# Subset statistics pre-summed on GpSimd ahead of the TensorE group averages, and a reordered start of the input loads

A Trainium2 kernel in raw Bass, reviewed for correctness before it was run.

## The reference

~~~python
import numpy as np
import jax
import jax.numpy as jnp
def _softmax(x, axis=-1):
    return jax.nn.softmax(x, axis=axis)
def _gelu(x):
    return jax.nn.gelu(x, approximate=True)
def _silu(x):
    return jax.nn.silu(x)
def _sigmoid(x):
    return jax.nn.sigmoid(x)
def _layernorm(x, axis=-1, eps=1e-05):
    m = jnp.mean(x, axis=axis, keepdims=True)
    v = jnp.var(x, axis=axis, keepdims=True)
    return (x - m) / jnp.sqrt(v + eps)
def _scatter_add(tgt, idx, src, axis=0):
    return tgt.at[idx].add(src)
def _segment_sum(src, seg, n):
    return jax.ops.segment_sum(src, seg, n)
kernel_name = 'mk_conv_preact_d1_conv_nchw1024_r2_cbe761'
def setup_inputs(seed: int=0):
    np.random.seed(seed)
    _w = jnp.asarray
    def _rec_inputs():
        import jax
        import jax.numpy as jnp
        _gk = jax.random.key(seed)
        x = -8.268e-05 + 0.9999 * jax.random.normal(jax.random.fold_in(_gk, 1), (32, 512, 28, 28), jnp.float32)
        return x
    x = _rec_inputs()
    def _L0_conv_setup():
        import jax, jax.numpy as jnp
        import numpy as np
        GROUPS = 4
        WEIGHT_LEVELS = 16
        ACT_LEVELS = 16
        BN_EPS = 1e-05
        def ste_round(v):
            return v + jax.lax.stop_gradient(jnp.round(v) - v)
        key = jax.random.key(seed)
        k_x, k_w = jax.random.split(key)
        B, C, H, W = (32, 512, 28, 28)
        Cg = C // GROUPS
        x = jax.random.normal(k_x, (B, C, H, W), dtype=jnp.float32)
        weight = jax.random.normal(k_w, (C, Cg), dtype=jnp.float32) * 0.05
        return {'x': x, 'weight': weight, 'lW': jnp.float32(-0.15), 'uW': jnp.float32(0.15), 'lA': jnp.float32(-2.0), 'uA': jnp.float32(2.0), 'gamma': jnp.ones((C,), jnp.float32), 'beta': jnp.zeros((C,), jnp.float32), 'running_mean': jnp.zeros((C,), jnp.float32), 'running_var': jnp.ones((C,), jnp.float32)}
    _L0_conv_all = _L0_conv_setup()
    _L0_conv_in = {k: v for k, v in _L0_conv_all.items() if k in ('weight', 'lW', 'uW', 'lA', 'uA', 'gamma', 'beta', 'running_mean', 'running_var')}
    del _L0_conv_all
    return {'x': x, 'L0_conv_weight': _L0_conv_in['weight'], 'L0_conv_lW': _L0_conv_in['lW'], 'L0_conv_uW': _L0_conv_in['uW'], 'L0_conv_lA': _L0_conv_in['lA'], 'L0_conv_uA': _L0_conv_in['uA'], 'L0_conv_gamma': _L0_conv_in['gamma'], 'L0_conv_beta': _L0_conv_in['beta'], 'L0_conv_running_mean': _L0_conv_in['running_mean'], 'L0_conv_running_var': _L0_conv_in['running_var']}
def reference(x, L0_conv_weight, L0_conv_lW, L0_conv_uW, L0_conv_lA, L0_conv_uA, L0_conv_gamma, L0_conv_beta, L0_conv_running_mean, L0_conv_running_var):
    import jax
    import jax.numpy as jnp
    def _L0_conv_ref(x, weight, lW, uW, lA, uA, gamma, beta, running_mean, running_var):
        import jax, jax.numpy as jnp
        import numpy as np
        GROUPS = 4
        WEIGHT_LEVELS = 16
        ACT_LEVELS = 16
        BN_EPS = 1e-05
        def ste_round(v):
            return v + jax.lax.stop_gradient(jnp.round(v) - v)
        B, C, H, W = x.shape
        G = GROUPS
        Cg = C // G
        identity = x
        perm = jnp.concatenate([jnp.arange(1, G), jnp.arange(1)])
        xg = x.reshape(B, G, Cg, H, W)[:, perm]
        xa = jnp.clip((xg - lA) / (uA - lA), 0.0, 1.0)
        xa = ste_round(xa * (ACT_LEVELS - 1)) / (ACT_LEVELS - 1)
        wq = jnp.clip((weight - lW) / (uW - lW), 0.0, 1.0)
        wq = ste_round(wq * (WEIGHT_LEVELS - 1)) / (WEIGHT_LEVELS - 1)
        wq = (wq - 0.5) * 2.0
        wg = wq.reshape(G, Cg, Cg)
        y = jnp.einsum('bgihw,goi->bgohw', xa, wg).reshape(B, C, H, W)
        inv = gamma / jnp.sqrt(running_var + BN_EPS)
        y = y * inv[None, :, None, None] + (beta - running_mean * inv)[None, :, None, None]
        y = jax.nn.relu(y)
        return y + identity
    def _gn(v, G=32, eps=1e-05):
        B_, C_, H_, W_ = v.shape
        g = v.reshape(B_, G, C_ // G, H_, W_)
        m = jnp.mean(g, axis=(2, 3, 4), keepdims=True)
        s = jnp.var(g, axis=(2, 3, 4), keepdims=True)
        return ((g - m) / jnp.sqrt(s + eps)).reshape(v.shape)
    def _ln_c(v, eps=1e-06):
        m = jnp.mean(v, axis=1, keepdims=True)
        s = jnp.var(v, axis=1, keepdims=True)
        return (v - m) / jnp.sqrt(s + eps)
    def _ln_t(v, eps=1e-05):
        m = jnp.mean(v, axis=-1, keepdims=True)
        s = jnp.var(v, axis=-1, keepdims=True)
        return (v - m) / jnp.sqrt(s + eps)
    def _to_tokens(v):
        B_, C_, H_, W_ = v.shape
        return v.reshape(B_, C_, H_ * W_).transpose(0, 2, 1)
    def _from_tokens(t, like):
        B_, C_, H_, W_ = like.shape
        return t.transpose(0, 2, 1).reshape(B_, C_, H_, W_)
    x = x + _L0_conv_ref(_gn(x), L0_conv_weight, L0_conv_lW, L0_conv_uW, L0_conv_lA, L0_conv_uA, L0_conv_gamma, L0_conv_beta, L0_conv_running_mean, L0_conv_running_var)
    return x
_drawn_inputs = setup_inputs
def setup_inputs(seed=0):
    import zlib
    import numpy as np
    out = dict(_drawn_inputs(seed))
    spreads = {'L0_conv_gamma': (1.0, 0.2),
     'L0_conv_beta': (0.0, 0.28),
     'L0_conv_running_mean': (0.0, 0.271),
     'L0_conv_running_var': (1.0, 0.2)}
    factors = {}
    for name, (base, spread) in spreads.items():
        noise = np.random.default_rng([zlib.crc32(name.encode()), seed]).standard_normal(out[name].shape)
        drawn = base * np.exp(spread * noise) if base else spread * noise
        out[name] = jnp.asarray(drawn.astype(out[name].dtype))
    for name, factor in factors.items():
        out[name] = (out[name] * factor).astype(out[name].dtype)
    return out
~~~

## The kernel before

This version passed the check below.

~~~python
from contextlib import ExitStack
import concourse.bass as bass
from concourse import mybir
ALU = mybir.AluOpType
ACT = mybir.ActivationFunctionType
F32 = mybir.dt.float32
BF16 = mybir.dt.bfloat16
I16 = mybir.dt.int16
P = 128
CONV_GROUPS = 4
NORM_GROUPS = 32
NORM_EPS = 1e-5
BN_EPS = 1e-5
LEVELS = 16
TOP = float(LEVELS - 1)
RING = 4
PARTS = 3
AHEAD = 2
DMA = 16
def fused_norm_quantised_conv(nc, x, weight, lW, uW, lA, uA, gamma, beta, running_mean, running_var, out):
    B, C, H, W = x.shape
    G = CONV_GROUPS
    HW = H * W
    HALF = HW // 2
    PER_NORM = C // NORM_GROUPS
    SUBSETS = 4
    COUNT = HW // SUBSETS
    PAIRS = PER_NORM * SUBSETS
    assert C == G * P and B % RING == 0 and HALF <= nc.vector.BN_STATS_FMAX and HALF % 2 == 0
    TRIPS = B // RING
    x_v = x.rearrange("(t j) (g p) h w -> t j p g (h w)", p=P, j=RING)
    out_v = out.rearrange("(t j) (g p) h w -> t j p g (h w)", p=P, j=RING)
    with ExitStack() as ctx:
        def sb(name, shape, dtype):
            return ctx.enter_context(nc.sbuf_tensor(name, shape, dtype))
        def ps(name, shape, dtype):
            return ctx.enter_context(nc.psum_tensor(name, shape, dtype))
        def sem(name):
            return ctx.enter_context(nc.semaphore(name))
        xs = sb("xs", [P, RING, G, HW], F32)
        ys = sb("ys", [P, RING, G, HW], F32)
        levels = sb("levels", [P, 2, G, HW], I16)
        codes = sb("codes", [P, 2, G, HW], BF16)
        stats = sb("stats", [P, 2, G, SUBSETS, 3], F32)
        gmean = sb("gmean", [P, 2, G], F32)
        dev = sb("dev", [P, G, SUBSETS], F32)
        dev2 = sb("dev2", [P, G, SUBSETS], F32)
        std = sb("std", [P, 2, G], F32)
        half_var = sb("half_var", [P, 2, G], F32)
        rough = sb("rough", [P, 2, G], F32)
        newt = sb("newt", [P, 3, G], F32)
        three_halves = sb("three_halves", [P, G], F32)
        rstd = sb("rstd", [P, G], F32)
        mean_rstd = sb("mean_rstd", [P, G], F32)
        q_scale = sb("q_scale", [P, 2, G], F32)
        q_bias = sb("q_bias", [P, 2, G], F32)
        y_scale = sb("y_scale", [P, 2, G], F32)
        y_bias = sb("y_bias", [P, 2, G], F32)
        w_raw = sb("w_raw", [P, G, P], F32)
        w_lev = sb("w_lev", [P, G, P], I16)
        w_rest = sb("w_rest", [P, G, P], F32)
        w_t = sb("w_t", [P, PARTS, G, P], BF16)
        rows = sb("rows", [4 * G, P], F32)
        cols = sb("cols", [P, 4, G], F32)
        bounds = sb("bounds", [P, 4], F32)
        w_rng = sb("w_rng", [P, 3], F32)
        a_rng = sb("a_rng", [P, 4], F32)
        bn = sb("bn", [P, 8, G], F32)
        bias_bn = sb("bias_bn", [P, G], F32)
        floor = sb("floor", [P, G], F32)
        eps = sb("eps", [P, 3], F32)
        ident = sb("ident", [P, P], F32)
        avg = sb("avg", [P, P], F32)
        avg_n = sb("avg_n", [P, P], F32)
        prod = ps("prod", [P, 2, 2, 512], F32)
        mean_ps = ps("mean_ps", [P, 512], F32)
        var_ps = ps("var_ps", [P, 512], F32)
        prep_ps = ps("prep_ps", [P, G, P], F32)
        cols_ps = ps("cols_ps", [P, 512], F32)
        x_loaded = [sem(f"x_loaded{j}") for j in range(RING)]
        stored = [sem(f"stored{j}") for j in range(RING)]
        params_in = sem("params_in")
        weights_in = sem("weights_in")
        consts_done = sem("consts_done")
        eps_done = sem("eps_done")
        cols_done = sem("cols_done")
        bn_std_done = sem("bn_std_done")
        bn_var_in = sem("bn_var_in")
        w_scaled = sem("w_scaled")
        w_turned = sem("w_turned")
        w_ready = sem("w_ready")
        params_ready = sem("params_ready")
        prep_step = sem("prep_step")
        consts_step = sem("consts_step")
        stats_done = sem("stats_done")
        mean_summed = sem("mean_summed")
        mean_ready = sem("mean_ready")
        dev_ready = sem("dev_ready")
        var_summed = sem("var_summed")
        std_ready = sem("std_ready")
        rough_ready = sem("rough_ready")
        coef_ready = sem("coef_ready")
        coef_step = sem("coef_step")
        quantised = sem("quantised")
        capped = sem("capped")
        y_ready = sem("y_ready")
        multiplied = sem("multiplied")
        final = sem("final")
        def over_images(engine, image):
            for j in range(RING):
                image(0, j)
            with engine.Fori(1, TRIPS - 1) as t:
                for j in range(RING):
                    image(t, j)
            for j in range(RING):
                image(TRIPS - 1, j)
        def later(t, j, by):
            return t + (j + by) // RING, (j + by) % RING
        def inside(t, j, by=0):
            return not isinstance(t, int) or 0 <= RING * t + j + by < B
        block = ctx.enter_context(nc.Block())
        @block.sync
        def _(sync):
            sync.dma_start(w_raw[:], weight.rearrange("(g o) i -> o g i", o=P)).then_inc(weights_in, DMA)
            def load(t, j):
                if inside(t, j, -RING):
                    n = RING * t + j
                    sync.wait_ge(quantised, G * (n - RING) + G)
                    sync.wait_ge(y_ready, G * (n - RING) + G)
                sync.dma_start(xs[:, j], x_v[t, j]).then_inc(x_loaded[j], DMA)
            def store(t, j):
                sync.wait_ge(final, G * (RING * t + j) + G)
                sync.dma_start(out_v[t, j], ys[:, j]).then_inc(stored[j], DMA)
            for j in range(RING):
                load(0, j)
            with sync.Fori(0, TRIPS - 1) as t:
                for j in range(RING):
                    load(t + 1, j)
                    store(t, j)
            for j in range(RING):
                store(TRIPS - 1, j)
            for j in range(RING):
                sync.wait_ge(stored[j], DMA * TRIPS)
        @block.scalar
        def _(act):
            for k, scalar in enumerate((lW, uW, lA, uA)):
                act.dma_start(bounds[:, k:k + 1], scalar.to_broadcast([P, 1])).then_inc(params_in, DMA)
            for k, vec in enumerate((gamma, beta, running_mean, running_var)):
                act.dma_start(rows[k * G:k * G + G, :], vec.rearrange("(g p) -> g p", p=P)).then_inc(params_in, DMA)
            act.wait_ge(eps_done, 1)
            act.wait_ge(bn_var_in, 1)
            nc.scalar.activation(bn[:, 0], cols[:, 3], ACT.Sqrt, bias=eps[:, 1:2]).then_inc(bn_std_done, 1)
            def image(t, j):
                n, par = RING * t + j, j % 2
                act.wait_ge(mean_summed, n + 1)
                nc.scalar.activation(gmean[:, par], mean_ps[:, 0:G], ACT.Identity).then_inc(mean_ready, 1)
                act.wait_ge(var_summed, n + 1)
                nc.scalar.activation(half_var[:, par], var_ps[:, 0:G], ACT.Identity, bias=eps[:, 2:3], scale=0.5)
                nc.scalar.activation(std[:, par], var_ps[:, 0:G], ACT.Sqrt, bias=eps[:, 0:1]).then_inc(std_ready, 1)
                act.wait_ge(coef_ready, n + 1)
                if inside(t, j, -2):
                    act.wait_ge(capped, 2 * (n - 2) + 2)
                for g in range(G):
                    src = (g + 1) % G
                    nc.scalar.activation(levels[:, par, g], xs[:, j, src], ACT.Relu,
                                         bias=q_bias[:, par, src:src + 1],
                                         scale=q_scale[:, par, src:src + 1]).then_inc(quantised, 1)
            over_images(act, image)
        @block.gpsimd
        def _(pool):
            step = [0]
            def chained(ins):
                step[0] += 1
                ins.then_inc(consts_step, 1)
                pool.wait_ge(consts_step, step[0])
            nc.gpsimd.memset(eps[:, 0:1], NORM_EPS)
            nc.gpsimd.memset(eps[:, 2:3], 0.5 * NORM_EPS)
            nc.gpsimd.memset(three_halves[:], 1.5)
            nc.gpsimd.memset(eps[:, 1:2], BN_EPS).then_inc(eps_done, 1)
            nc.gpsimd.memset(ident[:], 0.0)
            chained(nc.gpsimd.memset(avg[:], 1.0 / PAIRS))
            nc.gpsimd.affine_select(out=ident[:], in_=ident[:], compare_op=ALU.not_equal, fill=1.0, base=0,
                                    pattern=[[-1, P]], channel_multiplier=1)
            blocks = avg[:].rearrange("p (b c) -> p b c", c=PER_NORM)
            chained(nc.gpsimd.affine_select(out=blocks, in_=blocks, compare_op=ALU.is_ge, fill=0.0, base=0,
                                            pattern=[[-PER_NORM, P // PER_NORM], [0, PER_NORM]], channel_multiplier=1))
            chained(nc.gpsimd.affine_select(out=blocks, in_=blocks, compare_op=ALU.is_ge, fill=0.0, base=PER_NORM - 1,
                                            pattern=[[PER_NORM, P // PER_NORM], [0, PER_NORM]], channel_multiplier=-1))
            nc.gpsimd.tensor_scalar(avg_n[:], avg[:], 1.0 / COUNT, None, ALU.mult).then_inc(consts_done, 1)
            pool.wait_ge(params_ready, 1)
            LINKS = 6
            def linked(t, j, k, ins):
                ins.then_inc(coef_step, 1)
                pool.wait_ge(coef_step, LINKS * (RING * t + j) + k)
            def deviations(t, j):
                par = j % 2
                pool.wait_ge(mean_ready, RING * t + j + 1)
                linked(t, j, 1, nc.gpsimd.tensor_tensor(dev[:], stats[:, par, :, :, 1],
                                                        gmean[:, par].unsqueeze(2).to_broadcast([P, G, SUBSETS]),
                                                        ALU.subtract))
                nc.gpsimd.tensor_tensor(dev2[:], dev[:], dev[:], ALU.mult).then_inc(dev_ready, 1)
            def coefficients(t, j):
                par = j % 2
                pool.wait_ge(rough_ready, RING * t + j + 1)
                linked(t, j, 2, nc.gpsimd.tensor_tensor(newt[:, 0], rough[:, par], rough[:, par], ALU.mult))
                linked(t, j, 3, nc.gpsimd.tensor_tensor(newt[:, 1], newt[:, 0], half_var[:, par], ALU.mult))
                linked(t, j, 4, nc.gpsimd.tensor_tensor(newt[:, 2], three_halves[:], newt[:, 1], ALU.subtract))
                linked(t, j, 5, nc.gpsimd.tensor_tensor(rstd[:], newt[:, 2], rough[:, par], ALU.mult))
                linked(t, j, 6, nc.gpsimd.tensor_tensor(mean_rstd[:], gmean[:, par], rstd[:], ALU.mult))
                nc.gpsimd.tensor_tensor(y_bias[:, par], bias_bn[:], mean_rstd[:], ALU.subtract)
                nc.gpsimd.tensor_scalar(y_scale[:, par], rstd[:], 1.0, None, ALU.add)
                nc.gpsimd.tensor_scalar(q_scale[:, par], rstd[:], a_rng[:, 2:3], None, ALU.mult)
                nc.gpsimd.tensor_scalar(q_bias[:, par], mean_rstd[:], bounds[:, 2:3], a_rng[:, 3:4],
                                        ALU.add, ALU.mult).then_inc(coef_ready, 1)
            def affine(t, j, g):
                par = j % 2
                nc.gpsimd.tensor_scalar(ys[:, j, g], xs[:, j, g], y_scale[:, par, g:g + 1], y_bias[:, par, g:g + 1],
                                        ALU.mult, ALU.add).then_inc(y_ready, 1)
            deviations(0, 0)
            coefficients(0, 0)
            def image(t, j):
                more = inside(t, j, 1)
                pool.wait_ge(coef_ready, RING * t + j + 1)
                if inside(t, j, -RING):
                    pool.wait_ge(stored[j], DMA * t)
                if more:
                    deviations(*later(t, j, 1))
                affine(t, j, 0)
                affine(t, j, 1)
                if more:
                    coefficients(*later(t, j, 1))
                affine(t, j, 2)
                affine(t, j, 3)
            over_images(pool, image)
        @block.vector
        def _(dve):
            step = [0]
            def chained(ins):
                step[0] += 1
                ins.then_inc(prep_step, 1)
                dve.wait_ge(prep_step, step[0])
            dve.wait_ge(params_in, 8 * DMA)
            nc.vector.tensor_tensor(w_rng[:, 0:1], bounds[:, 1:2], bounds[:, 0:1], ALU.subtract)
            chained(nc.vector.tensor_tensor(a_rng[:, 0:1], bounds[:, 3:4], bounds[:, 2:3], ALU.subtract))
            nc.vector.reciprocal(w_rng[:, 1:2], w_rng[:, 0:1])
            chained(nc.vector.reciprocal(a_rng[:, 1:2], a_rng[:, 0:1]))
            nc.vector.tensor_scalar(a_rng[:, 2:3], a_rng[:, 1:2], TOP, None, ALU.mult)
            nc.vector.tensor_scalar(a_rng[:, 3:4], a_rng[:, 1:2], -TOP, None, ALU.mult)
            dve.wait_ge(weights_in, DMA)
            chained(nc.vector.tensor_scalar(w_rest[:], w_raw[:], bounds[:, 0:1], w_rng[:, 1:2], ALU.subtract, ALU.mult))
            chained(nc.vector.tensor_scalar(w_rest[:], w_rest[:], 0.0, 1.0, ALU.max, ALU.min))
            chained(nc.vector.tensor_scalar(w_lev[:], w_rest[:], TOP, None, ALU.mult))
            nc.vector.tensor_scalar(w_rest[:], w_lev[:], 2.0, -TOP, ALU.mult, ALU.add)
            dve.wait_ge(cols_done, 1)
            nc.vector.tensor_copy(cols[:], cols_ps[:, 0:4 * G]).then_inc(bn_var_in, 1)
            dve.wait_ge(bn_std_done, 1)
            nc.vector.reciprocal(bn[:, 1], bn[:, 0])
            chained(nc.vector.tensor_scalar(bn[:, 2], cols[:, 3], eps[:, 1:2], None, ALU.add))
            chained(nc.vector.tensor_tensor(bn[:, 3], bn[:, 1], bn[:, 1], ALU.mult))
            chained(nc.vector.tensor_tensor(bn[:, 3], bn[:, 3], bn[:, 2], ALU.mult))
            chained(nc.vector.tensor_scalar(bn[:, 3], bn[:, 3], -0.5, 1.5, ALU.mult, ALU.add))
            chained(nc.vector.tensor_tensor(bn[:, 4], bn[:, 3], bn[:, 1], ALU.mult))
            chained(nc.vector.tensor_tensor(bn[:, 5], bn[:, 4], cols[:, 0], ALU.mult))
            nc.vector.tensor_scalar(bn[:, 6], bn[:, 5], 1.0 / (TOP * TOP), None, ALU.mult)
            chained(nc.vector.tensor_tensor(bn[:, 7], bn[:, 5], cols[:, 2], ALU.mult))
            nc.vector.tensor_tensor(floor[:], bn[:, 7], cols[:, 1], ALU.subtract)
            nc.vector.tensor_tensor(bias_bn[:], cols[:, 1], bn[:, 7], ALU.subtract).then_inc(params_ready, 1)
            for g in range(G):
                scaled = nc.vector.tensor_scalar(w_raw[:, g], w_rest[:, g], bn[:, 6, g:g + 1], None, ALU.mult)
            scaled.then_inc(w_scaled, 1)
            def weight_parts():
                dve.wait_ge(w_turned, 1)
                chained(nc.vector.tensor_copy(w_t[:, 0], prep_ps[:]))
                chained(nc.vector.tensor_tensor(w_rest[:], prep_ps[:], w_t[:, 0], ALU.subtract))
                chained(nc.vector.tensor_copy(w_t[:, 1], w_rest[:]))
                nc.vector.tensor_tensor(w_t[:, 2], w_rest[:], w_t[:, 1], ALU.subtract).then_inc(w_ready, 1)
            def image_stats(t, j, g):
                if g == 0:
                    dve.wait_ge(x_loaded[j], DMA * t + DMA)
                for h in range(2):
                    two = stats[:, j % 2, g, 2 * h:2 * h + 2].rearrange("p s k -> p (s k)")
                    done = nc.vector.bn_stats(two, xs[:, j, g, h * HALF:(h + 1) * HALF])
                if g == G - 1:
                    done.then_inc(stats_done, 1)
            def rough_rstd(t, j):
                dve.wait_ge(std_ready, RING * t + j + 1)
                nc.vector.reciprocal(rough[:, j % 2], std[:, j % 2]).then_inc(rough_ready, 1)
            def cap(t, j, half):
                two = slice(half * G // 2, (half + 1) * G // 2)
                dve.wait_ge(quantised, G * (RING * t + j) + (half + 1) * G // 2)
                nc.vector.tensor_scalar(codes[:, j % 2, two], levels[:, j % 2, two], TOP, None, ALU.min).then_inc(capped, 1)
            def finish(t, j, g):
                n = RING * t + j
                dve.wait_ge(y_ready, G * n + g + 1)
                dve.wait_ge(multiplied, G * n + g + 1)
                two = ys[:, j, g].rearrange("p (h f) -> p h f", h=2)
                nc.vector.scalar_tensor_tensor(out=two, in0=prod[:, g % 2, :, 0:HALF], scalar=floor[:, g:g + 1],
                                               in1=two, op0=ALU.max, op1=ALU.add).then_inc(final, 1)
            for g in range(G):
                image_stats(0, 0, g)
            weight_parts()
            rough_rstd(0, 0)
            for g in range(G):
                image_stats(0, 1, g)
            def image(t, j):
                more = inside(t, j, AHEAD)
                cap(t, j, 0)
                if more:
                    image_stats(*later(t, j, AHEAD), 0)
                cap(t, j, 1)
                if inside(t, j, 1):
                    rough_rstd(*later(t, j, 1))
                for g in range(G):
                    finish(t, j, g)
                    if more and g + 1 < G:
                        image_stats(*later(t, j, AHEAD), g + 1)
            over_images(dve, image)
        @block.tensor
        def _(pe):
            pe.wait_ge(consts_done, 1)
            pe.wait_ge(params_in, 8 * DMA)
            nc.tensor.transpose(cols_ps[:, 0:4 * G], rows[:], ident[0:4 * G, 0:4 * G]).then_inc(cols_done, 1)
            pe.wait_ge(w_scaled, 1)
            for g in range(G):
                turned = nc.tensor.transpose(prep_ps[:, g], w_raw[:, g], ident[:])
            turned.then_inc(w_turned, 1)
            def sum_means(t, j):
                pe.wait_ge(stats_done, RING * t + j + 1)
                for s in range(SUBSETS):
                    done = nc.tensor.matmul(mean_ps[:, 0:G], avg[:], stats[:, j % 2, :, s, 1],
                                            start=(s == 0), stop=(s == SUBSETS - 1))
                done.then_inc(mean_summed, 1)
            def sum_squares(t, j):
                for s in range(SUBSETS):
                    nc.tensor.matmul(var_ps[:, 0:G], avg_n[:], stats[:, j % 2, :, s, 2], start=(s == 0), stop=False)
                pe.wait_ge(dev_ready, RING * t + j + 1)
                for s in range(SUBSETS):
                    done = nc.tensor.matmul(var_ps[:, 0:G], avg[:], dev2[:, :, s], start=False, stop=(s == SUBSETS - 1))
                done.then_inc(var_summed, 1)
            def multiply(t, j, g):
                n = RING * t + j
                if g % 2 == 0:
                    pe.wait_ge(capped, 2 * n + g // 2 + 1)
                if inside(t, j, -1) or g >= 2:
                    pe.wait_ge(final, G * n + g - 1)
                for part in range(PARTS):
                    for h in range(2):
                        done = nc.tensor.matmul(prod[:, g % 2, h, 0:HALF], w_t[:, part, g],
                                                codes[:, j % 2, g, h * HALF:(h + 1) * HALF],
                                                start=(part == 0), stop=(part == PARTS - 1))
                done.then_inc(multiplied, 1)
            sum_means(0, 0)
            sum_squares(0, 0)
            pe.wait_ge(w_ready, 1)
            def image(t, j):
                more = inside(t, j, 1)
                if more:
                    sum_means(*later(t, j, 1))
                multiply(t, j, 0)
                if more:
                    sum_squares(*later(t, j, 1))
                for g in range(1, G):
                    multiply(t, j, g)
            over_images(pe, image)
_INS = ["x", "L0_conv_weight", "L0_conv_lW", "L0_conv_uW", "L0_conv_lA", "L0_conv_uA", "L0_conv_gamma",
        "L0_conv_beta", "L0_conv_running_mean", "L0_conv_running_var"]
def kernel(**inputs):
    import numpy as np
    import concourse.bacc as bacc
    from concourse.bass_utils import run_bass_kernel_spmd
    nc = bacc.Bacc("TRN2", target_bir_lowering=False, num_devices=1)
    arrays, args = {}, []
    for name in _INS:
        a = np.ascontiguousarray(inputs[name])
        if a.size == 1:
            a = a.reshape(1, 1)
        arrays[f"in_{name}"] = a
        args.append(nc.dram_tensor(f"in_{name}", a.shape, mybir.dt.from_np(a.dtype), kind="ExternalInput").ap())
    shape = arrays["in_x"].shape
    args.append(nc.dram_tensor("out", shape, F32, kind="ExternalOutput").ap())
    fused_norm_quantised_conv(nc, *args)
    result = run_bass_kernel_spmd(nc, [arrays], core_ids=[0])
    return result.results[0]["out"]
~~~

## The change

The four `bn_stats` subsets per channel are now added on GpSimd before the group average, so TensorE does one matmul for the means and two for the variance instead of four and eight. `sum_subsets` produces `stat_sums`, and `deviations` reduces the squared deviations to `dev2_sum`. TensorE splits the work into `average_stats` and `average_deviations`, the second placed after the first product of the current image. The first image is loaded ahead of the weights, and the other three initial loads wait until the small parameters have arrived.

~~~diff
--- before.py
+++ after.py
@@ -41,11 +41,15 @@
         ys = sb("ys", [P, RING, G, HW], F32)
         levels = sb("levels", [P, 2, G, HW], I16)
         codes = sb("codes", [P, 2, G, HW], BF16)
         stats = sb("stats", [P, 2, G, SUBSETS, 3], F32)
+        pair_sums = sb("pair_sums", [P, G, 2, 3], F32)
+        stat_sums = sb("stat_sums", [P, 2, G, 3], F32)
         gmean = sb("gmean", [P, 2, G], F32)
         dev = sb("dev", [P, G, SUBSETS], F32)
         dev2 = sb("dev2", [P, G, SUBSETS], F32)
+        dev2_pairs = sb("dev2_pairs", [P, G, 2], F32)
+        dev2_sum = sb("dev2_sum", [P, G], F32)
         std = sb("std", [P, 2, G], F32)
         half_var = sb("half_var", [P, 2, G], F32)
         rough = sb("rough", [P, 2, G], F32)
         newt = sb("newt", [P, 3, G], F32)
@@ -92,8 +96,9 @@
         params_ready = sem("params_ready")
         prep_step = sem("prep_step")
         consts_step = sem("consts_step")
         stats_done = sem("stats_done")
+        stats_summed = sem("stats_summed")
         mean_summed = sem("mean_summed")
         mean_ready = sem("mean_ready")
         dev_ready = sem("dev_ready")
         var_summed = sem("var_summed")
@@ -120,8 +125,9 @@
             return not isinstance(t, int) or 0 <= RING * t + j + by < B
         block = ctx.enter_context(nc.Block())
         @block.sync
         def _(sync):
+            sync.dma_start(xs[:, 0], x_v[0, 0]).then_inc(x_loaded[0], DMA)
             sync.dma_start(w_raw[:], weight.rearrange("(g o) i -> o g i", o=P)).then_inc(weights_in, DMA)
             def load(t, j):
                 if inside(t, j, -RING):
                     n = RING * t + j
@@ -130,9 +136,10 @@
                 sync.dma_start(xs[:, j], x_v[t, j]).then_inc(x_loaded[j], DMA)
             def store(t, j):
                 sync.wait_ge(final, G * (RING * t + j) + G)
                 sync.dma_start(out_v[t, j], ys[:, j]).then_inc(stored[j], DMA)
-            for j in range(RING):
+            sync.wait_ge(params_in, 8 * DMA)
+            for j in range(1, RING):
                 load(0, j)
             with sync.Fori(0, TRIPS - 1) as t:
                 for j in range(RING):
                     load(t + 1, j)
@@ -187,27 +194,37 @@
             chained(nc.gpsimd.affine_select(out=blocks, in_=blocks, compare_op=ALU.is_ge, fill=0.0, base=PER_NORM - 1,
                                             pattern=[[PER_NORM, P // PER_NORM], [0, PER_NORM]], channel_multiplier=-1))
             nc.gpsimd.tensor_scalar(avg_n[:], avg[:], 1.0 / COUNT, None, ALU.mult).then_inc(consts_done, 1)
             pool.wait_ge(params_ready, 1)
-            LINKS = 6
+            LINKS = 9
             def linked(t, j, k, ins):
                 ins.then_inc(coef_step, 1)
                 pool.wait_ge(coef_step, LINKS * (RING * t + j) + k)
+            def sum_subsets(t, j):
+                par = j % 2
+                pool.wait_ge(stats_done, RING * t + j + 1)
+                linked(t, j, 1, nc.gpsimd.tensor_tensor(pair_sums[:], stats[:, par, :, 0:2], stats[:, par, :, 2:4],
+                                                        ALU.add))
+                nc.gpsimd.tensor_tensor(stat_sums[:, par], pair_sums[:, :, 0], pair_sums[:, :, 1],
+                                        ALU.add).then_inc(stats_summed, 1)
             def deviations(t, j):
                 par = j % 2
                 pool.wait_ge(mean_ready, RING * t + j + 1)
-                linked(t, j, 1, nc.gpsimd.tensor_tensor(dev[:], stats[:, par, :, :, 1],
+                linked(t, j, 2, nc.gpsimd.tensor_tensor(dev[:], stats[:, par, :, :, 1],
                                                         gmean[:, par].unsqueeze(2).to_broadcast([P, G, SUBSETS]),
                                                         ALU.subtract))
-                nc.gpsimd.tensor_tensor(dev2[:], dev[:], dev[:], ALU.mult).then_inc(dev_ready, 1)
+                linked(t, j, 3, nc.gpsimd.tensor_tensor(dev2[:], dev[:], dev[:], ALU.mult))
+                linked(t, j, 4, nc.gpsimd.tensor_tensor(dev2_pairs[:], dev2[:, :, 0:2], dev2[:, :, 2:4], ALU.add))
+                nc.gpsimd.tensor_tensor(dev2_sum[:], dev2_pairs[:, :, 0], dev2_pairs[:, :, 1],
+                                        ALU.add).then_inc(dev_ready, 1)
             def coefficients(t, j):
                 par = j % 2
                 pool.wait_ge(rough_ready, RING * t + j + 1)
-                linked(t, j, 2, nc.gpsimd.tensor_tensor(newt[:, 0], rough[:, par], rough[:, par], ALU.mult))
-                linked(t, j, 3, nc.gpsimd.tensor_tensor(newt[:, 1], newt[:, 0], half_var[:, par], ALU.mult))
-                linked(t, j, 4, nc.gpsimd.tensor_tensor(newt[:, 2], three_halves[:], newt[:, 1], ALU.subtract))
-                linked(t, j, 5, nc.gpsimd.tensor_tensor(rstd[:], newt[:, 2], rough[:, par], ALU.mult))
-                linked(t, j, 6, nc.gpsimd.tensor_tensor(mean_rstd[:], gmean[:, par], rstd[:], ALU.mult))
+                linked(t, j, 5, nc.gpsimd.tensor_tensor(newt[:, 0], rough[:, par], rough[:, par], ALU.mult))
+                linked(t, j, 6, nc.gpsimd.tensor_tensor(newt[:, 1], newt[:, 0], half_var[:, par], ALU.mult))
+                linked(t, j, 7, nc.gpsimd.tensor_tensor(newt[:, 2], three_halves[:], newt[:, 1], ALU.subtract))
+                linked(t, j, 8, nc.gpsimd.tensor_tensor(rstd[:], newt[:, 2], rough[:, par], ALU.mult))
+                linked(t, j, 9, nc.gpsimd.tensor_tensor(mean_rstd[:], gmean[:, par], rstd[:], ALU.mult))
                 nc.gpsimd.tensor_tensor(y_bias[:, par], bias_bn[:], mean_rstd[:], ALU.subtract)
                 nc.gpsimd.tensor_scalar(y_scale[:, par], rstd[:], 1.0, None, ALU.add)
                 nc.gpsimd.tensor_scalar(q_scale[:, par], rstd[:], a_rng[:, 2:3], None, ALU.mult)
                 nc.gpsimd.tensor_scalar(q_bias[:, par], mean_rstd[:], bounds[:, 2:3], a_rng[:, 3:4],
@@ -215,16 +232,18 @@
             def affine(t, j, g):
                 par = j % 2
                 nc.gpsimd.tensor_scalar(ys[:, j, g], xs[:, j, g], y_scale[:, par, g:g + 1], y_bias[:, par, g:g + 1],
                                         ALU.mult, ALU.add).then_inc(y_ready, 1)
+            sum_subsets(0, 0)
             deviations(0, 0)
             coefficients(0, 0)
             def image(t, j):
                 more = inside(t, j, 1)
                 pool.wait_ge(coef_ready, RING * t + j + 1)
                 if inside(t, j, -RING):
                     pool.wait_ge(stored[j], DMA * t)
                 if more:
+                    sum_subsets(*later(t, j, 1))
                     deviations(*later(t, j, 1))
                 affine(t, j, 0)
                 affine(t, j, 1)
                 if more:
@@ -323,21 +342,16 @@
             pe.wait_ge(w_scaled, 1)
             for g in range(G):
                 turned = nc.tensor.transpose(prep_ps[:, g], w_raw[:, g], ident[:])
             turned.then_inc(w_turned, 1)
-            def sum_means(t, j):
-                pe.wait_ge(stats_done, RING * t + j + 1)
-                for s in range(SUBSETS):
-                    done = nc.tensor.matmul(mean_ps[:, 0:G], avg[:], stats[:, j % 2, :, s, 1],
-                                            start=(s == 0), stop=(s == SUBSETS - 1))
-                done.then_inc(mean_summed, 1)
-            def sum_squares(t, j):
-                for s in range(SUBSETS):
-                    nc.tensor.matmul(var_ps[:, 0:G], avg_n[:], stats[:, j % 2, :, s, 2], start=(s == 0), stop=False)
+            def average_stats(t, j):
+                pe.wait_ge(stats_summed, RING * t + j + 1)
+                nc.tensor.matmul(mean_ps[:, 0:G], avg[:], stat_sums[:, j % 2, :, 1], start=True,
+                                 stop=True).then_inc(mean_summed, 1)
+                nc.tensor.matmul(var_ps[:, 0:G], avg_n[:], stat_sums[:, j % 2, :, 2], start=True, stop=False)
+            def average_deviations(t, j):
                 pe.wait_ge(dev_ready, RING * t + j + 1)
-                for s in range(SUBSETS):
-                    done = nc.tensor.matmul(var_ps[:, 0:G], avg[:], dev2[:, :, s], start=False, stop=(s == SUBSETS - 1))
-                done.then_inc(var_summed, 1)
+                nc.tensor.matmul(var_ps[:, 0:G], avg[:], dev2_sum[:], start=False, stop=True).then_inc(var_summed, 1)
             def multiply(t, j, g):
                 n = RING * t + j
                 if g % 2 == 0:
                     pe.wait_ge(capped, 2 * n + g // 2 + 1)
@@ -348,18 +362,18 @@
                         done = nc.tensor.matmul(prod[:, g % 2, h, 0:HALF], w_t[:, part, g],
                                                 codes[:, j % 2, g, h * HALF:(h + 1) * HALF],
                                                 start=(part == 0), stop=(part == PARTS - 1))
                 done.then_inc(multiplied, 1)
-            sum_means(0, 0)
-            sum_squares(0, 0)
+            average_stats(0, 0)
+            average_deviations(0, 0)
             pe.wait_ge(w_ready, 1)
             def image(t, j):
                 more = inside(t, j, 1)
                 if more:
-                    sum_means(*later(t, j, 1))
+                    average_stats(*later(t, j, 1))
                 multiply(t, j, 0)
                 if more:
-                    sum_squares(*later(t, j, 1))
+                    average_deviations(*later(t, j, 1))
                 for g in range(1, G):
                     multiply(t, j, g)
             over_images(pe, image)
 _INS = ["x", "L0_conv_weight", "L0_conv_lW", "L0_conv_uW", "L0_conv_lA", "L0_conv_uA", "L0_conv_gamma",
~~~

## The check

The check is the build for the chip, then a run in the instruction-level simulator with its race detector on. The run must end, and the outputs must be finite and agree with the reference within bounds. The ways it can end:

A. it passes
B. a data race: two accesses to the same memory (SBUF, PSUM or DRAM) that nothing orders, a PSUM bank conflict among them
C. a semaphore race: a wait that different increments can meet, or an increment or clear that is not ordered with a wait and can change what the wait sees
D. deadlock or hang: instructions wait on each other for ever, whether the build finds the cycle, the simulator stops, or the run times out
E. NaN or inf turns up in an output or on the way
F. wrong values: finite, but they differ from the reference by more than the check allows
G. a read of memory that was never written or still holds another tile's data, or an access out of bounds
H. the build refuses the kernel: no space, an operand or instruction that the hardware rules do not allow, or a check of the builder such as low-precision accumulation
I. the chip stops the program with an error

## The review, before the run

Write n for the image index `RING*t+j`.

**`var_ps`, the place deserving the least trust.** Its opening matmul moved forward. `average_stats(n+1)` now writes it with `start=True` before `multiply(n, 0)`, while ACT must have finished reading image n there.
- PE waits `stats_summed >= n+2`, which GpSimd raises in `sum_subsets(n+1)`.
- That comes after `pool.wait_ge(coef_ready, RING * t + j + 1)`. `coefficients(n)` waited on `rough_ready`, which follows `std_ready`, raised by ACT's second `var_ps` read.
- The `half_var` read is earlier in ACT's in-order stream. No overlap exists.
- The group stays open across `multiply(n, 0)`, but `prod` occupies other banks. The written bits of `var_ps` therefore survive until the `start=False` matmul.

**`mean_ps`.** The same chain covers ACT's read of image n. `mean_ps` and `var_ps` are separate 2 KiB banks, so ACT reading means during the variance matmul does not collide. PSUM is exactly 8 banks, unchanged.

**`stats`.** DVE refills a parity slot for n+2 only after `cap(n, 0)`. That needs `quantised`, hence `coef_ready` of n. Both GpSimd readers are finished by then: `pair_sums` by link 1 and `dev` by link 2. PE no longer reads `stats`.

**`stat_sums` (two slots).** Slot n is rewritten by `sum_subsets(n+2)`, after `coef_ready` of n+1. PE's unsignalled variance matmul is covered by the later `var_summed`, because matmuls complete in order.

**Single-buffered scratch.**
- `pair_sums`: its reader raises `stats_summed`, and `deviations(n)` waits `mean_ready`, downstream of it. The next write is later.
- `dev`, `dev2`: every reader is a `linked` instruction (links 3 and 4).
- `dev2_pairs`, `dev2_sum`: `dev_ready` → `var_summed` → `std_ready` → `rough_ready` is waited in `coefficients(n)` before `deviations(n+1)`.

The GpSimd-to-GpSimd dependencies therefore each have a semaphore wait, which the Trainium skill's GPSIMD Engine Reference requires across Q7 cores.

**Link counts.** Per image: 1 in `sum_subsets`, 2–4 in `deviations`, 5–9 in `coefficients`; `LINKS = 9`. All nine for n+1 run in order inside image n, so `9*n + k` is exact. The total is 9·32 = 288, up from 192. Nothing seen bounds a semaphore below that.

**Other counts.** `stats_summed`, `mean_summed`, `dev_ready` and `var_summed` rise once per image. There is one call for image 0, then `more` calls for 1–31, with `more` false only at t=7, j=3.

**Deadlock.** Before `multiply(n, 0)`, PE at image n now depends on GpSimd having passed `stored[j]`.
- That store is image n−4, needing only `final` of n−4.
- `stats_done` for n+1 needs `finish(n-1, 2)`, which needs `multiply(n-1, 2)` and `affine(n-1, 2)`. Both precede image n in their engines' streams.
- At start, DVE does image-0 statistics before `weight_parts`. PE's `w_turned` precedes `average_stats(0, 0)`, and `rough_rstd(0, 0)` does not wait on anything behind it.
- Sync's `params_in` wait depends on ACT DMAs issued without any wait.

**Load reorder.** `x_loaded[0]` gets one increment for image 0, and the loop starts at j=1. 128 is the full `params_in` total, so no subset of those DMAs can meet the wait.

**Shapes.** `stats[:, par, :, 0:2]` is `[P, 4, 2, 3]`, matching `pair_sums`. The inner six elements are contiguous. `pair_sums[:, :, 0]` is `[P, 4, 3]`. Matmul operands are `[P, 4]` fp32. GpSimd touches no PSUM. `bn_stats` writes all six fields, so summing the count field reads nothing uninitialised.

**Numerics.** Summing over subsets before the linear group average is algebraically identical. `avg` keeps 1/64 and `avg_n` 1/(64·196). Only fp32 summation order moves, which could flip a few rare quantisation roundings, as before.

**Chances.** A 0.87, B 0.04, C 0.01, D 0.02, E 0.01, F 0.02, G 0.01, H 0.02, I 0.00

Forecast: A

## The result

The version passed the check.

## Which parts matter

Each of these was run through the same check:

- the change without its part at lines 327 to 361 (from `def sum_means(t, j):`) of the kernel before: passed the check

## Why

The verdict on the whole change and on one variant comes from runs. The orderings below are read from the code, and every slip named is not run.

**What the second run shows.** With the TensorE part left out, PE keeps `sum_means` and `sum_squares`, reads `stats` and `dev2` directly, and `stats_summed` has no waiter. That passed. So the new GpSimd sums, the renumbered links and the load reorder are clean beside the old TensorE half, and the new TensorE half is clean beside them. No GpSimd-less variant was run.

**`stat_sums`.** GpSimd writes it and raises `stats_summed`. PE waits `pe.wait_ge(stats_summed, RING * t + j + 1)` before both matmuls that read it. Had `average_stats` kept the old wait on `stats_done`, which DVE raises before GpSimd has summed anything, nothing would order the read after the write.

**`var_ps`.** The `start=True` matmul for image n+1 now comes before `multiply(n, 0)`. ACT's two reads for image n end in `std_ready`. DVE's `rough_rstd` waits for it, GpSimd's `coefficients` waits `rough_ready`, and only then does `sum_subsets` of n+1 raise `stats_summed`. DVE gives a second chain: in its stream `rough_rstd` of n precedes the `image_stats` call that raises `stats_done` for n+1.

**The open variance group.** The subset sums enter with `start=True, stop=False`, and the deviations follow with `start=False, stop=True`. Between them `multiply` writes `prod`, which has its own four banks; `var_ps` fills a whole 2 KiB bank. The skill page on PSUM says a starting matmul clears the written bits over its bank, so a `prod` group cannot disturb this one. With `start=True` in `average_deviations`, on a chip the first term would be overwritten and the variance would lose its within-subset part.

**Link counts.** Links 1, 2–4 and 5–9 are issued in that order for each image, and `LINKS = 9` makes every wait exact, ending at 9·32 = 288. With `LINKS` left at 6, link 1 of image 1 would wait for 7 while the semaphore already stood at 9, so the wait would order nothing.

**`dev2_sum`.** `dev_ready` moved from the `dev2` product to the last sum. On the old instruction, PE could have read `dev2_sum` before it was written.

**Scratch reuse.** `dev2_sum` of n is read by the matmul that raises `var_summed`. GpSimd reaches `deviations` of n+1 only after `coefficients` of n waited on `rough_ready`, which lies behind it.

**Loads.** `xs[:, 0]` is loaded once up front, and `for j in range(1, RING):` skips it. With the range left at `RING`, `x_loaded[0]` would stand 16 too high and the wait for image 4, `DMA * t + DMA` = 32, could pass before that image had landed.

**Numbers.** The group average is linear, so summing the four subsets first changes only the fp32 order. `avg` is still 1/64 and `avg_n` 1/(64·196).

The runs give no error margin, so how many quantised levels moved is unknown. They give no times, so whether the change is faster is also unknown.

## On a chip

The check's race detector counts a PSUM bank conflict as a race, but the pass is not a run on silicon: the skill page on PSUM says colliding accesses to one bank raise an error on silicon, and here the chains of semaphores read from the code are what rule that out. Speed is open as well: the skill page on SBUF says GpSimd shares a port pair with VectorE, so the added GpSimd additions may wait behind VectorE work, and no time was shown.

## The review in hindsight

The forecast was right. The deciding step was following `stats_summed` back through `coefficients`, `rough_ready` and `std_ready` to ACT's last read of `var_ps`, which closes the moved `start=True` matmul.

Two steps were loose. "That store is image n−4, needing only `final` of n−4" leaves out sync's own order: `load(t + 1, j)` stands before `store(t, j)`, so that store also sits behind the load's waits on `quantised` and `y_ready`. Those too concern image n−4, so the conclusion stands.

The review also cites the Trainium skill's GPSIMD page, which requires a wait across Q7 cores, in support of the waits on these GpSimd dependencies. The page asks for it where an instruction reads partitions a different core wrote. The new additions combine values within one partition, so that rule does not reach them; the waits are there all the same, and the page does not say that they could be dropped.

The review used one chain for `var_ps` and did not note the second one through DVE.

## What to carry to other kernels

When a reduction moves from one engine to another, check that each consumer's wait moved to the new producer's semaphore, and that the signal sits on the last instruction of the new chain. When a matmul that opens an accumulation group moves earlier, trace its new wait back to the last reader of that bank, and check that matmuls of other groups issued while this group is open use other banks. When instructions join a counted chain, recompute the per-trip stride as well as each position.
